# A change to a kernel

A Trainium2 kernel in raw Bass. Each change is traced through the code before it is run; then its result is given, and at the end why.

## The inputs

From the reference program:

~~~python
kernel_name = 'mk_vit_tower_d1_tok_img768_r4_6ebbcb'
~~~

The reference program's inputs, by name, type and shape:

~~~text
x: float32 [32, 3, 96, 96]
L0_tok_W: float32 [192, 768]
L0_tok_b: float32 [192]
L0_attn_w_norm1: float32 [192]
L0_attn_W_in: float32 [384, 192]
L0_attn_W_gate: float32 [384, 192]
L0_attn_W_xproj: float32 [128, 384]
L0_attn_W_dt: float32 [384, 96]
L0_attn_b_dt: float32 [384]
L0_attn_A_log: float32 [384, 16]
L0_attn_D_skip: float32 [384]
L0_attn_W_out: float32 [192, 384]
L0_attn_w_ffn_norm: float32 [192]
L0_attn_W_up: float32 [512, 192]
L0_attn_W_gate_ffn: float32 [512, 192]
L0_attn_W_down: float32 [192, 512]
L0_ffn_scale: float32 [192]
L0_ffn_gate_w: float32 [16, 192]
L0_ffn_gate_b: float32 [16]
L0_ffn_w1: float32 [16, 192, 384]
L0_ffn_b1: float32 [16, 384]
L0_ffn_w2: float32 [16, 192, 192]
L0_ffn_b2: float32 [16, 192]
~~~

## The kernel

This version passes the check below. Parts that the changes do not touch are left out, as marked.

~~~python
from contextlib import ExitStack
import numpy as np
import concourse.bass as bass
import concourse.mybir as mybir
F32 = mybir.dt.float32
F32R = mybir.dt.float32r
ALU = mybir.AluOpType
ACT = mybir.ActivationFunctionType
AX = mybir.AxisListType
P = 128
IMAGES, TOKENS_PER_IMAGE = 32, 36
CHUNK_IMAGES = 8
CHUNKS = IMAGES // CHUNK_IMAGES
T = CHUNK_IMAGES * TOKENS_PER_IMAGE
PATCH_DIM, HIDDEN, INNER, STATES, DT_RANK, FFN_DIM = 768, 192, 384, 16, 96, 512
REST = HIDDEN - P
EXPERTS, TOP_K, EXPERT_DIM = 16, 4, 192
KP = PATCH_DIM // P
NJ = INNER // P
# ... lines 20 to 22 left out
PAIRS = EXPERTS // 2
UNITS = 3 * PAIRS
PAIR_COLS = 6 * P
LIMIT, ALPHA = 7.0, 1.702
PAD_LOGIT = -3.0e38
MIX_ROWS = 32 + EXPERTS
DOWNS = 3 * (UNITS // 2)
CUTS = (4, 7, 7, 7, 7)
NC = len(CUTS)
TOKENS = tuple(n * TOKENS_PER_IMAGE for n in CUTS)
BEGIN = tuple(sum(TOKENS[:c]) for c in range(NC))
TM = max(TOKENS)
HM = TM // 2
# ... lines 36 to 39 left out
FILL_SLOTS, A_SLOTS, STATE_SLOTS, READ_SLOTS = 2, 3, 3, 3
# ... lines 41 to 51 left out
        self.sem, self.per_cut, self.unit = semaphore, per_cut, unit
    def at(self, cut, k):
        return (cut * self.per_cut + k) * self.unit
def stored_pieces(c):
    out, at, end = [], BEGIN[c], BEGIN[c] + TOKENS[c]
    while at < end:
        chunk, first = divmod(at, T)
        n = min(T - first, end - at)
        out.append((at - BEGIN[c], chunk, first, n))
# ... lines 61 to 73 left out
    turns += [[("xproj", 0), ("dt_in", 0)], [("bc_copy", 0), ("bc_high", 0)],
              [("bc_low", 0), ("delta", 0), ("delta_abs", 0)], [("delta_max", 0)], [("delta", 1), ("delta_abs", 1)],
              [("delta_max", 1), ("delta_exp", 0), ("factor", 0)]]
    for k in range(FACTORS):
        turns.append([("poly", k)] + ([("factor", k + 1)] if k + 1 < FACTORS else []))
    return turns + [[("log1p", 0), ("drive", 0)]]
def c_turns():
    return [[("c_spread", p), ("c_copy", p)] for p in range(C_PAIRS)]
def after_scan():
    turns = [[("outproj", 0)], [("outproj", 1)], [("y1_add", 0), ("square2", 0)], [("variance2", 0)],
             [("roots2", 0), ("power2", 0)], [("diagonal2", 0)], [("spread2", 0)], [("scale2", 0)]]
    for k in range(NF):
        turns += [[("ffn_up", k), ("ffn_tanh", k)], [("ffn_product", k)]]
    return turns + [[("down", 0)], [("down", 1)], [("h1", 0)], [("mean3", 0)], [("center3", 0), ("square3", 0)],
                    [("variance3", 0)], [("roots3", 0), ("power3", 0)], [("diagonal3", 0)], [("spread3", 0)],
                    [("scale3", 0), ("t_high", 0)], [("t_low", 0)]]
def expert_turns():
    unit_turns = []
# ... lines 92 to 102 stand in the diff
    out, downs, ready = [], 0, []
    for n, turn in enumerate(turns):
        out.append(list(turn))
        for step, un in turn:
            if step == "x_scale" and un % 2:
                ready += [(n + 2, 3 * (un // 2) + k) for k in range(3)]
        room = 2 if len(ready) > 3 else 1
        while ready and room and ready[0][0] <= n:
            out[-1].append(("x_down", ready.pop(0)[1]))
            downs += 1
            room -= 1
    while ready:
        out.append([("x_down", ready.pop(0)[1])])
        downs += 1
    assert downs == DOWNS
    return out + [[("x_finish", 0)]]
def of_cut(c, turns):
    return [[(c, *step) for step in turn] for turn in turns]
def schedule():
    out = []
    splits = [(0, "split_w1", n) for n in range(2 * PAIRS)]
    before, after, experts = [], [], []
# ... lines 125 to 128 left out
    def follow():
# ... lines 130 to 135 left out
        if step == "t_low":
# ... lines 137 to 179 left out
    last = NC - 1
    out += [(last, "collect", SCAN_STEPS - 2), (last, "collect", SCAN_STEPS - 1), (last, "y", NJ - 1)]
    after += of_cut(last, after_scan())
# ... lines 183 to 190 left out
def vit_tower(nc, patches, embed_w, in_w, in_w_rest, xproj_w, dt_w, out_w, ffn_w, ffn_w_rest,
# ... lines 192 to 195 left out
    with ExitStack() as ctx:
        def sb(name, shape, dt=F32):
            return ctx.enter_context(nc.sbuf_tensor(name, shape, dt))
        def bank(name, n=1):
            return ctx.enter_context(nc.psum_tensor(name, [P, n, 512], F32))
        def signal(name, per_cut, unit=1):
            return Signal(ctx.enter_context(nc.semaphore(name)), per_cut, unit)
        w_embed = sb("w_embed", [P, KP, 2 * P])
        w_in = sb("w_in", [P, 2, INNER])
        w_in_rest = sb("w_in_rest", [P, 2, INNER])
        w_xproj = sb("w_xproj", [P, NJ, P])
        w_dt = sb("w_dt", [DT_RANK, INNER])
        w_out = sb("w_out", [P, NJ, 2 * P])
        w_ffn = sb("w_ffn", [P, 2, FFN_DIM])
        w_ffn_rest = sb("w_ffn_rest", [P, 2, FFN_DIM])
        w_down = sb("w_down", [P, NF, 2 * P])
        w_router = sb("w_router", [P, EXPERTS])
        w_router_rest = sb("w_router_rest", [P, EXPERTS])
        b_router = sb("b_router", [HM, EXPERTS])
        w2 = sb("w2", [P, UNITS, HIDDEN])
        b2 = sb("b2", [P, 2 * P])
        vec = sb("vec", [P, vectors.shape[1]])
        decay = sb("decay", [P, NJ, STATES])
        pick_state = sb("pick_state", [P, 2, P], F32R)
        mean_ones = sb("mean_ones", [P, P])
        mean_rest = sb("mean_rest", [P, P])
        ident = sb("ident", [P, P])
        ones = sb("ones", [HM, P])
        after_wait = sb("after_wait", [HM, 1])
        minus_half = sb("minus_half", [HM, 2 * ROW_TILES])
        shifts = sb("shifts", [P, FACTORS])
        at, first = {}, 0
        for name, n in (("embed_b", 2), ("norm1", 2), ("norm2", 2), ("norm3", 2), ("dt_b", NJ),
                        ("skip", NJ), ("b1_gate", UNITS), ("b1_linear", UNITS)):
            at[name] = first
            first += n
        def col(name, k):
            return vec[:, at[name] + k:at[name] + k + 1]
        h0s = sb("h0s", [P, 3, 2, TM])
        y1s = sb("y1s", [P, 3, 2, TM])
        zs = sb("zs", [P, 2, NJ, TM])
        dts = sb("dts", [P, 2, NJ, TM])
        us = sb("us", [P, 2, NJ, TM])
        bc_parts = sb("bc_parts", [P, 2, TM], F32R)
        c_all = sb("c_all", [P, STATES, TM])
        x_patch = sb("x_patch", [P, KP, TM])
# ... lines 242 to 244 left out
        roots_1 = sb("roots_1", [HM, 2, 2 * ROW_TILES])
        diag_1 = sb("diag_1", [HM, 2 * ROW_TILES, HM])
# ... lines 247 to 258 left out
        roots_2 = sb("roots_2", [HM, 2, 2 * ROW_TILES])
        diag_2 = sb("diag_2", [HM, 2 * ROW_TILES, HM])
# ... lines 261 to 265 left out
        t_high = sb("t_high", [P, 2, TM], F32R)
        t_low = sb("t_low", [P, 2, TM], F32R)
        base = sb("base", [P, 2, TM])
        logits = sb("logits", [HM, ROW_TILES, EXPERTS + 4])
        replaced = sb("replaced", [HM, ROW_TILES, EXPERTS + 4])
        top8 = sb("top8", [HM, ROW_TILES, 8])
        top4 = sb("top4", [HM, ROW_TILES, 8])
        route = sb("route", [HM, ROW_TILES, EXPERTS])
        chosen = sb("chosen", [HM, ROW_TILES, EXPERTS])
        route_sum = sb("route_sum", [HM, 2, ROW_TILES])
        mix_w = sb("mix_w", [P, TM])
        mix_half = sb("mix_half", [EXPERTS, TM])
        route_rows = sb("route_rows", [P, ROUTE_SLOTS, TM])
        hid = sb("hid", [P, HID_TILES, TM])
        result = sb("result", [P, 2 * TM])
        HALF = PAIR_COLS // 2
        w1 = sb("w1", [P, 2, 3, PAIR_COLS], F32R)
        scratch = sb("scratch", [P, max(9 * TM, 3 * 2 * HALF)])
# ... lines 284 to 291 stand in the diff
        post = bank("post")[:, 0, :]
        gate_up = bank("gate_up")[:, 0, :]
        linear_up = bank("linear_up")[:, 0, :]
        sums = bank("sums")[:, 0, :]
        mix_rows = [nc.dram_tensor(f"mix_rows{k}", [EXPERTS, TM], F32).ap() for k in range(2)]
        w1_store = nc.dram_tensor("w1_store", [PAIRS, P, 3, PAIR_COLS], F32).ap()
        first_tiles = [signal(f"first_tiles{n}", 0) for n in range(EMBED_PARTS)]
        load_embed = signal("load_embed", 0)
        load_ssm = signal("load_ssm", 0)
        decay_turned = signal("decay_turned", 0)
        load_decay = signal("load_decay", 0)
        load_late = signal("load_late", 0)
        constants = signal("constants", 0)
        rows_zeroed = signal("rows_zeroed", 0)
        in_halved = signal("in_halved", 0)
        bias_raised = signal("bias_raised", 0)
# ... lines 308 to 365 left out
        h1_ready = signal("h1_ready", 1)
        pe_mean3 = signal("pe_mean3", 1)
        is_centered3 = signal("is_centered3", 1)
        base_scaled = signal("base_scaled", 1)
        base_ready = signal("base_ready", 1)
        t_ready = signal("t_ready", 2)
        t_high_ready = signal("t_high_ready", 1)
        t_low_ready = signal("t_low_ready", 1)
        pe_logits = signal("pe_logits", 1)
        route_steps = signal("route_steps", 10)
        route_exp = signal("route_exp", 1)
        pe_mix = signal("pe_mix", 1)
        mix_copied = signal("mix_copied", 1)
        mix_halved = signal("mix_halved", 1)
        mix_kept = signal("mix_kept", 1, 16)
        route_in = [signal(f"route_in{k}", UNITS // ROUTE_SLOTS, 32) for k in range(ROUTE_SLOTS)]
# ... lines 382 to 390 stand in the diff
        hid_ready = signal("hid_ready", UNITS)
        pe_hid = signal("pe_hid", UNITS // 2)
        result_part = signal("result_part", 3)
        stored = signal("stored", 0)
        block = ctx.enter_context(nc.Block())
        def run(steps):
            for c, step, i in ORDER:
                if step in steps:
                    steps[step](c, i)
        raw_decay = result[:, 2 * P:2 * P + NJ * GROUPS_PER_BLOCK]
        raw_state = result[0:64, 0:2 * P].rearrange("p (k n) -> p k n", k=2)
        def tok(c):
            return TOKENS[c]
        def half(bank_, c, k):
            return bank_[:, k * tok(c):(k + 1) * tok(c)]
        def both(bank_, c):
            return bank_[:, 0:2 * tok(c)].rearrange("p (k t) -> p k t", k=2)
        def pair(tile, i, c):
# ... lines 409 to 423 left out
        LATE_LOADS = ((w_out[:, :, :], out_w), (w_ffn[:, :, :], ffn_w), (w_ffn_rest[0:REST, :, :], ffn_w_rest),
                      (w_down[:, :, :], ffn_down), (w_router[:, :], router_w),
                      (w_router_rest[0:REST, :], router_w_rest),
                      (b_router[:, :], router_b.to_broadcast([HM, EXPERTS])),
                      (w2[:, :, :], expert_w2), (b2[0:EXPERTS, 0:HIDDEN], expert_b2))
        @block.sync
        def _(sp):
# ... lines 431 to 467 left out
            def x_linear(c, un):
                e = un // 3
                if un % 3 == 2 and (e + 2 < PAIRS or c + 1 < NC):
                    sp.wait_ge(pe_linear.sem, pe_linear.at(c, un + 1))
# ... lines 472 to 479 left out
            def x_scale(c, un):
                if un + ROUTE_SLOTS < UNITS:
                    sp.wait_ge(hid_ready.sem, hid_ready.at(c, un + 1))
                    load_route(c, un + ROUTE_SLOTS)
            def x_finish(c, _):
# ... lines 485 to 509 left out
            run({"split_w1": split_w1, "embedded": embedded_, "x_start": x_start, "x_scale": x_scale,
                 "x_linear": x_linear, "x_finish": x_finish})
# ... lines 512 to 514 left out
        def _(pe):
            def mm(out, lhsT, rhs, start, stop, shared=False):
                return nc.tensor.matmul(out, lhsT, rhs, start=start, stop=stop, skip_group_check=shared)
            def embed(c, part):
# ... lines 519 to 523 left out
                for k in (2 * part, 2 * part + 1):
                    for m in range(2):
                        last = mm(half(pre, c, m), w_embed[:, k, m * P:(m + 1) * P], x_patch[:, k, 0:tok(c)],
                                  k == 0 and m == 0, k == KP - 1, True)
                if part == EMBED_PARTS - 1:
                    last.then_inc(pe_embed.sem, 1)
# ... lines 530 to 541 left out
            def token_means(bank_, x, c, done):
                h = tok(c) // 2
                for i in range(ROW_TILES):
                    o = bank_[0:h, i:i + 1]
                    mm(o, x[:, 0, h * i:h * (i + 1)], mean_ones[:, 0:1], True, False)
                    last = mm(o, x[:, 1, h * i:h * (i + 1)], mean_rest[:, 0:1], False, True)
                last.then_inc(done.sem, 1)
            def spread_roots(bank_, diag, n, c, done):
                h = tok(c) // 2
                out = bank_[:, 0:n * ROW_TILES * h].rearrange("p (k t) -> p k t", t=h)
                mm(out, ones[0:h, :], diag[0:h, 0:n * ROW_TILES, 0:h], True, True).then_inc(done.sem, 1)
# ... lines 553 to 571 left out
            def xproj(c, _):
                pe.wait_ge(z_ready.sem, z_ready.at(c, NJ))
                for j in range(NJ):
                    last = mm(half(pre, c, 0), w_xproj[:, j, :], zs[:, c % 2, j, 0:tok(c)], j == 0, j == NJ - 1)
                last.then_inc(pe_xproj.sem, 1)
            def delta(c, part):
# ... lines 578 to 582 left out
                for j in ((0, 1) if part == 0 else (2,)):
                    last = mm(half(pre, c, j % 2), w_dt[:, j * P:(j + 1) * P], dt_in[:, 0:tok(c)], True, True)
                last.then_inc(pe_dt.sem, 1)
# ... lines 586 to 588 left out
            def c_spread(c, p):
# ... lines 590 to 596 left out
                for k in range(2):
                    last = pick(half(pre, c, k), 1, 2 * p + k, c)
                last.then_inc(pe_c.sem, 1)
            def fill(c, i):
# ... lines 601 to 606 left out
                for k in range(2):
                    last = pick(half(fills[:, i % FILL_SLOTS, :], c, k), 0, 2 * i % STATES + k, c)
                last.then_inc(pe_b.sem, 1)
            def collect(c, i):
# ... lines 611 to 614 left out
                for k in range(2):
                    last = mm(half(y_sum, c, 0), ident[:, :], half(read[:, i % READ_SLOTS, :], c, k),
                              r == 0 and k == 0, r == STEPS_PER_BLOCK - 1 and k == 1)
                last.then_inc(pe_y.sem, 1)
            def outproj(c, m):
# ... lines 620 to 625 left out
                for j in range(NJ):
                    last = mm(half(post, c, m), w_out[:, j, m * P:(m + 1) * P], y[:, j, 0:tok(c)],
                              j == 0, j == NJ - 1)
                if m:
                    last.then_inc(pe_out.sem, 1)
# ... lines 631 to 643 left out
            def down(c, m):
                if m == 0:
                    pe.wait_ge(ffn_ready.sem, ffn_ready.at(c, NF))
                for k in range(NF):
                    last = mm(half(post, c, m), w_down[:, k, m * P:(m + 1) * P], ffn[:, k, 0:tok(c)],
                              k == 0, k == NF - 1)
                if m:
                    last.then_inc(pe_down.sem, 1)
# ... lines 652 to 655 left out
                pe.wait_ge(squared2.sem, squared2.at(c, 2))
                token_means(post, squares2, c, pe_var2)
            def spread3(c, _):
                pe.wait_ge(root_spread2.sem, root_spread2.at(c, 2))
                spread_roots(post, diag_2, 2, c, pe_root2)
            def x_logits(c, _):
                if not c:
                    pe.wait_ge(bias_raised.sem, 1)
                else:
                    pe.wait_ge(gate_min.sem, gate_min.at(c - 1, UNITS))
                pe.wait_ge(t_ready.sem, t_ready.at(c, 2))
                h = tok(c) // 2
                for i in range(ROW_TILES):
                    o = gate_up[0:h, EXPERTS * i:EXPERTS * (i + 1)]
                    mm(o, t_in[:, 0, h * i:h * (i + 1)], w_router[:, :], True, False)
                    last = mm(o, t_in[:, 1, h * i:h * (i + 1)], w_router_rest[:, :], False, True)
# ... lines 672 to 678 stand in the diff
                    last = nc.tensor.transpose(linear_up[0:EXPERTS, h * i:h * (i + 1)], route[0:h, i, :],
                                               ident[0:h, 0:h])
                last.then_inc(pe_mix.sem, 1)
            def x_start(c, _):
                pe.wait_ge(mix_copied.sem, mix_copied.at(c, 1))
                if not c:
                    pe.wait_ge(constants.sem, 1)
                else:
                    pe.wait_ge(result_part.sem, result_part.at(c - 1, 3))
                for m in range(2):
                    mm(half(sums, c, m), b2[:, m * P:(m + 1) * P], mix_w[:, 0:tok(c)], m == 0, False, True)
            def experts_up(bank_, e, first, c):
                cols = slice(first, first + P)
                o = half(bank_, c, 0)
                w = w1[:, e % 2, :, cols]
                high, low = t_high[:, :, 0:tok(c)], t_low[:, :, 0:tok(c)]
                mm(o, w[:, 0, :], high[:, 0, :], True, False)
                mm(o, w[:, 1, :], high[:, 0, :], False, False)
                mm(o, w[:, 0, :], low[:, 0, :], False, False)
                mm(o, w[:, 2, :], high[:, 1, :], False, False)
                return mm(o, w[:, 2, :], low[:, 1, :], False, True)
            def x_gate(c, un):
                e, k = divmod(un, 3)
                if k == 0:
                    pe.wait_ge(w1_in[e % 2].sem, w1_in[e % 2].at(c, e // 2 + 1))
                if un:
                    pe.wait_ge(gate_min.sem, gate_min.at(c, un))
                else:
                    pe.wait_ge(route_steps.sem, route_steps.at(c, 1))
                    pe.wait_ge(t_high_ready.sem, t_high_ready.at(c, 1))
                    pe.wait_ge(t_low_ready.sem, t_low_ready.at(c, 1))
                experts_up(gate_up, e, 2 * k * P, c).then_inc(pe_gate.sem, 1)
# ... lines 711 to 717 stand in the diff
            def x_down(c, n):
                two, part = divmod(n, 3)
                first = 2 * two
                last_pair = two == UNITS // 2 - 1
                if part == 0:
                    pe.wait_ge(hid_ready.sem, hid_ready.at(c, first + 2))
                if part < 2:
                    un = first + part
                    mm(half(sums, c, 0), w2[:, un, 0:P], hid[:, un % HID_TILES, 0:tok(c)], False,
                       un == UNITS - 1, True)
                else:
                    for k in range(2):
                        last = mm(half(sums, c, 1)[k * REST:(k + 1) * REST, :], w2[:, first + k, P:HIDDEN],
                                  hid[:, (first + k) % HID_TILES, 0:tok(c)], False, last_pair, True)
                    last.then_inc(pe_hid.sem, 1)
            run({"embed": embed, "mean": mean, "variance": variance, "spread": spread, "inproj": inproj,
# ... lines 734 to 736 left out
                 "x_turn": x_turn, "x_start": x_start, "x_gate": x_gate, "x_linear": x_linear, "x_down": x_down})
        @block.scalar
        def _(act):
            def activate(out, in_, func, **kw):
                return nc.scalar.activation(out, in_, func, **kw)
            def embedded_(c, _):
# ... lines 743 to 745 left out
                for m in range(2):
                    activate(h0s[:, c % 3, m, 0:tok(c)], half(pre, c, m), ACT.Identity, bias=col("embed_b", m))\
                        .then_inc(embedded.sem, 1)
            def square(c, _):
                act.wait_ge(is_centered.sem, is_centered.at(c, 1))
                activate(squares[:, :, 0:tok(c)], centered[:, :, 0:tok(c)], ACT.Square).then_inc(squared.sem, 1)
                if not c:
                    act.wait_ge(decay_turned.sem, 1)
                    activate(decay_rows[:, :], post[0:NJ * GROUPS_PER_BLOCK, 0:P], ACT.Exp).then_inc(decay_exp.sem, 1)
            def gate(c, j):
                act.wait_ge(pe_in.sem, pe_in.at(c, j + 1))
                activate(gate_tanh[:, 0:tok(c)], half(pre, c, 1), ACT.Tanh, scale=0.5).then_inc(tanh_ready.sem, 1)
            def dt_in_copy(c, _):
                act.wait_ge(pe_xproj.sem, pe_xproj.at(c, 1))
                activate(dt_in[:, 0:tok(c)], half(pre, c, 0)[0:DT_RANK], ACT.Copy).then_inc(dt_in_ready.sem, 1)
            def bc_high(c, _):
# ... lines 762 to 764 left out
                activate(bc_parts[0:32, c % 2, 0:tok(c)], bc[:, 0:tok(c)], ACT.Copy).then_inc(bc_high_done.sem, 1)
            def delta_abs(c, part):
                act.wait_ge(pe_dt.sem, pe_dt.at(c, part + 1))
                for j in ((0, 1) if part == 0 else (2,)):
                    activate(sp_exp[:, j, 0:tok(c)], half(pre, c, j % 2), ACT.Abs, bias=col("dt_b", j))\
                        .then_inc(v_abs.sem, 1)
            def delta_exp(c, _):
                act.wait_ge(v_abs.sem, v_abs.at(c, NJ))
                e = sp_exp[:, :, 0:tok(c)]
                activate(e, e, ACT.Exp, scale=-1.0).then_inc(exp_ready.sem, 1)
            def factor(c, k):
# ... lines 776 to 779 left out
                activate(factors[:, k % FACTOR_SLOTS, :, 0:tok(c)], sp_exp[:, :, 0:tok(c)], ACT.Square,
                         bias=shifts[:, k:k + 1]).then_inc(factor_ready.sem, 1)
            def c_copy(c, p):
# ... lines 783 to 785 left out
                activate(c_all[:, 2 * p:2 * p + 2, 0:tok(c)], both(pre, c), ACT.Copy).then_inc(c_ready.sem, 1)
            def decay_step(c, i):
# ... lines 788 to 796 left out
                for k in range(2):
                    last = activate(over_images(half(a_bar[:, i % A_SLOTS, :], c, k)),
                                    over_images(dts[:, c % 2, j, 0:tok(c)]), ACT.Exp,
                                    scale=decay[:, j, n + k:n + k + 1])
                last.then_inc(decayed.sem, 1)
            def split_w1(_, n):
# ... lines 803 to 807 left out
                activate(w1[:, e % 2, 0, cols], w1_raw[:, n % 3, 0, :], ACT.Copy)
                activate(w1[:, e % 2, 2, cols], w1_raw[:, n % 3, 1, :], ACT.Copy).then_inc(w1_high_done.sem, 1)
            def square2(c, _):
                act.wait_ge(y1_added.sem, y1_added.at(c, 1))
                activate(squares2[:, :, 0:tok(c)], y1s[:, c % 3, :, 0:tok(c)], ACT.Square).then_inc(squared2.sem, 1)
            def ffn_tanh(c, k):
                act.wait_ge(pe_ffn.sem, pe_ffn.at(c, k + 1))
                activate(ffn_tanhs[:, 0:tok(c)], half(post, c, 0), ACT.Tanh, scale=0.5).then_inc(tanh_ready2.sem, 1)
            def square3(c, _):
                act.wait_ge(is_centered3.sem, is_centered3.at(c, 1))
                activate(squares2[:, :, 0:tok(c)], centered3[:, :, 0:tok(c)], ACT.Square).then_inc(squared2.sem, 1)
            def t_high_copy(c, _):
                if c:
                    act.wait_ge(pe_linear.sem, pe_linear.at(c - 1, UNITS))
                act.wait_ge(t_ready.sem, t_ready.at(c, 2))
                activate(t_high[:, :, 0:tok(c)], t_in[:, :, 0:tok(c)], ACT.Copy).then_inc(t_high_ready.sem, 1)
            def x_exp(c, _):
                act.wait_ge(route_steps.sem, route_steps.at(c, 6))
                r = route[0:tok(c) // 2, :, :]
                activate(r, r, ACT.Exp).then_inc(route_exp.sem, 1)
            def x_mix(c, _):
                act.wait_ge(pe_mix.sem, pe_mix.at(c, 1))
                activate(mix_w[0:EXPERTS, 0:tok(c)], half(linear_up, c, 0)[0:EXPERTS], ACT.Copy)\
                    .then_inc(mix_copied.sem, 1)
                if c:
                    act.wait_ge(mix_kept.sem, mix_kept.at(c - 1, 1))
# ... lines 834 to 845 stand in the diff
                    act.wait_ge(gate_act.sem, gate_act.at(c, un))
                activate(g_tanh[:, 0:tok(c)], g_min[un % 2][:, 0:tok(c)], ACT.Tanh, scale=ALPHA / 2)\
                    .then_inc(g_tanh_ready.sem, 1)
            act.wait_ge(load_embed.sem, 16 * len(EMBED_LOADS))
            act.wait_ge(constants.sem, 1)
# ... lines 851 to 857 stand in the diff
            def center(c, _):
                dve.wait_ge(pe_mean.sem, pe_mean.at(c, 1))
                dve.tensor_tensor(centered[:, :, 0:tok(c)], h0s[:, c % 3, :, 0:tok(c)], twice(half(pre, c, 0)),
                                  ALU.subtract).then_inc(is_centered.sem, 1)
            def raise_roots(root, bank_, ln_eps, rms_eps, c, done):
                h = tok(c) // 2
                v = bank_[0:h, 0:ROW_TILES]
                dve.tensor_scalar(root[0:h, 0, 0:ROW_TILES], v, ln_eps, None, ALU.add)
                dve.tensor_scalar(root[0:h, 0, ROW_TILES:], v, 1.0 + rms_eps, ln_eps * rms_eps, ALU.mult, ALU.add)\
                    .then_inc(done.sem, 1)
            def make_diagonal(root, diag, n, c, done):
                h, n = tok(c) // 2, n * ROW_TILES
                dve.tensor_tensor(diag[0:h, 0:n, 0:h], ident[0:h, 0:h].unsqueeze(1).to_broadcast([h, n, h]),
                                  root[0:h, 1, 0:n].unsqueeze(2).to_broadcast([h, n, h]), ALU.mult)\
                    .then_inc(done.sem, 1)
            def roots(c, _):
# ... lines 874 to 878 left out
            def scale(c, _):
                dve.wait_ge(pe_root.sem, pe_root.at(c, 1))
                for m in range(2):
                    dve.scalar_tensor_tensor(normed[:, m, 0:tok(c)], centered[:, m, 0:tok(c)], col("norm1", m),
                                             half(pre, c, 1), ALU.mult, ALU.mult).then_inc(norm_ready.sem, 1)
                    if m == 0:
                        dve.tensor_tensor(y1s[:, c % 3, :, 0:tok(c)], centered[:, :, 0:tok(c)],
                                          twice(half(pre, c, 0)), ALU.mult)
            def z_product(c, j):
                dve.wait_ge(tanh_ready.sem, tanh_ready.at(c, j + 1))
                dve.scalar_tensor_tensor(zs[:, c % 2, j, 0:tok(c)], gate_tanh[:, 0:tok(c)], 1.0, half(pre, c, 0),
                                         ALU.add, ALU.mult).then_inc(z_ready.sem, 1)
# ... lines 891 to 898 left out
            def delta_max(c, part):
                js = (0, 1) if part == 0 else (2,)
                dve.wait_ge(v_abs.sem, v_abs.at(c, js[-1] + 1))
                for j in js:
                    dve.tensor_scalar(us[:, c % 2, j, 0:tok(c)], half(pre, c, j % 2), col("dt_b", j), 0.0,
                                      ALU.add, ALU.max).then_inc(v_max.sem, 1)
            def poly(c, k):
# ... lines 906 to 909 left out
                dve.scalar_tensor_tensor(dt, factors[:, k % FACTOR_SLOTS, :, 0:tok(c)], LOG1P[k][1],
                                         dt if k else sp_exp[:, :, 0:tok(c)], ALU.add, ALU.mult)\
                    .then_inc(poly_done.sem, 1)
            def log1p(c, _):
# ... lines 914 to 916 left out
                dve.scalar_tensor_tensor(dt, dt, LOG1P_SCALE, us[:, c % 2, :, 0:tok(c)], ALU.mult, ALU.add)\
                    .then_inc(poly_done.sem, 1)
            def drive(c, _):
                if not c:
                    dve.wait_ge(poly_done.sem, poly_done.at(c, POLY_STEPS))
                    dve.tensor_tensor(us[:, c % 2, :, 0:tok(c)], dts[:, c % 2, :, 0:tok(c)], zs[:, c % 2, :, 0:tok(c)],
                                      ALU.mult).then_inc(u_ready.sem, 1)
            def drive_b(c, i):
# ... lines 925 to 929 left out
                dve.tensor_tensor(b_x, twice(us[:, c % 2, j, 0:tok(c)]), b_x, ALU.mult).then_inc(bx_ready.sem, 1)
            def advance(c, i):
# ... lines 932 to 937 left out
                dve.tensor_tensor_scan(pair(state, i, c), pair(a_bar, i, c), pair(fills, i, c), 0.0,
                                       ALU.mult, ALU.add).then_inc(scanned.sem, 1)
            def y_block(c, j):
                dve.wait_ge(pe_y.sem, pe_y.at(c, STEPS_PER_BLOCK * (j + 1)))
                dve.scalar_tensor_tensor(y[:, j, 0:tok(c)], zs[:, c % 2, j, 0:tok(c)], col("skip", j),
                                         half(y_sum, c, 0), ALU.mult, ALU.add).then_inc(y_ready.sem, 1)
            def y1_add(c, _):
                dve.wait_ge(pe_out.sem, pe_out.at(c, 1))
                y1 = y1s[:, c % 3, :, 0:tok(c)]
                dve.tensor_tensor(y1, y1, both(post, c), ALU.add).then_inc(y1_added.sem, 1)
# ... lines 948 to 953 left out
            def scale2(c, _):
                dve.wait_ge(pe_root2.sem, pe_root2.at(c, 1))
                for m in range(2):
                    dve.scalar_tensor_tensor(normed2[:, m, 0:tok(c)], y1s[:, c % 3, m, 0:tok(c)], col("norm2", m),
                                             half(post, c, 0), ALU.mult, ALU.mult).then_inc(norm_ready2.sem, 1)
            def ffn_product(c, k):
                dve.wait_ge(tanh_ready2.sem, tanh_ready2.at(c, k + 1))
                dve.scalar_tensor_tensor(ffn_gate[:, 0:tok(c)], ffn_tanhs[:, 0:tok(c)], 1.0, half(post, c, 0),
                                         ALU.add, ALU.mult).then_inc(ffn_gated.sem, 1)
                dve.wait_ge(ffn_gated.sem, ffn_gated.at(c, k + 1))
                dve.scalar_tensor_tensor(ffn[:, k, 0:tok(c)], ffn_gate[:, 0:tok(c)], 0.5, half(post, c, 1),
                                         ALU.mult, ALU.mult).then_inc(ffn_ready.sem, 1)
            def h1(c, _):
                dve.wait_ge(pe_down.sem, pe_down.at(c, 1))
                y1, h0 = y1s[:, c % 3, :, 0:tok(c)], h0s[:, c % 3, :, 0:tok(c)]
                dve.tensor_tensor(y1, y1, both(post, c), ALU.add).then_inc(y2_added.sem, 1)
                dve.wait_ge(y2_added.sem, y2_added.at(c, 1))
                dve.tensor_tensor(h0, h0, y1, ALU.add).then_inc(h1_ready.sem, 1)
# ... lines 972 to 981 left out
            def scale3(c, _):
                dve.wait_ge(pe_root2.sem, pe_root2.at(c, 2))
                for m in range(2):
                    dve.scalar_tensor_tensor(t_in[:, m, 0:tok(c)], centered3[:, m, 0:tok(c)], col("norm3", m),
                                             half(post, c, 1), ALU.mult, ALU.mult).then_inc(t_ready.sem, 1)
                dve.tensor_tensor(base[:, :, 0:tok(c)], centered3[:, :, 0:tok(c)], twice(half(post, c, 0)), ALU.mult)\
                    .then_inc(base_scaled.sem, 1)
            def t_low_rest(c, _):
                dve.wait_ge(t_high_ready.sem, t_high_ready.at(c, 1))
                dve.tensor_tensor(t_low[:, :, 0:tok(c)], t_in[:, :, 0:tok(c)], t_high[:, :, 0:tok(c)].bitcast(F32),
                                  ALU.subtract).then_inc(t_low_ready.sem, 1)
            def x_topk(c, _):
# ... lines 994 to 998 left out
                dve.tensor_tensor(scores, gate_up[0:h, 0:ROW_TILES * E].rearrange("p (i e) -> p i e", e=E),
                                  b_router[0:h, :].unsqueeze(1).to_broadcast([h, ROW_TILES, E]), ALU.add)\
# ... lines 1001 to 1003 left out
                for i in range(ROW_TILES):
                    last = dve.max(top8[0:h, i, :], logits[0:h, i, 0:E])
                last.then_inc(route_steps.sem, 1)
# ... lines 1007 to 1010 left out
                for i in range(ROW_TILES):
                    last = dve.match_replace(replaced[0:h, i, :], top4[0:h, i, :], logits[0:h, i, :], -PAD_LOGIT)
                last.then_inc(route_steps.sem, 1)
                dve.wait_ge(route_steps.sem, route_steps.at(c, 4))
                dve.tensor_tensor(chosen[0:h, :, :], replaced[0:h, :, 0:E], scores, ALU.not_equal)\
                    .then_inc(route_steps.sem, 1)
                dve.tensor_tensor(route[0:h, :, :], scores, top8[0:h, :, 0:1].to_broadcast([h, ROW_TILES, E]),
                                  ALU.subtract).then_inc(route_steps.sem, 1)
            def x_route(c, _):
                E, h = EXPERTS, tok(c) // 2
                r = route[0:h, :, :]
                dve.wait_ge(route_steps.sem, route_steps.at(c, 5))
                dve.wait_ge(route_exp.sem, route_exp.at(c, 1))
                dve.tensor_tensor(r, r, chosen[0:h, :, :], ALU.mult).then_inc(route_steps.sem, 1)
                dve.wait_ge(route_steps.sem, route_steps.at(c, 7))
                dve.reduce_sum(route_sum[0:h, 0, :], r, AX.X).then_inc(route_steps.sem, 1)
                dve.wait_ge(route_steps.sem, route_steps.at(c, 8))
                dve.reciprocal(route_sum[0:h, 1, :], route_sum[0:h, 0, :]).then_inc(route_steps.sem, 1)
                dve.wait_ge(route_steps.sem, route_steps.at(c, 9))
                dve.tensor_tensor(r, r, route_sum[0:h, 1, :].unsqueeze(2).to_broadcast([h, ROW_TILES, E]), ALU.mult)\
                    .then_inc(route_steps.sem, 1)
            def x_min(c, un):
                dve.wait_ge(pe_gate.sem, pe_gate.at(c, un + 1))
                if un >= 2:
# ... lines 1035 to 1046 stand in the diff
                    dve.wait_ge(glu_ready.sem, glu_ready.at(c, un))
                dve.scalar_tensor_tensor(g_act[:, 0:tok(c)], g_tanh[:, 0:tok(c)], 1.0, g_min[un % 2][:, 0:tok(c)],
                                         ALU.add, ALU.mult).then_inc(gate_act.sem, 1)
            def x_finish(c, _):
                n = tok(c)
                if c:
                    dve.wait_ge(stored.sem, 16 * stores_until(c - 1))
                dve.wait_ge(base_ready.sem, base_ready.at(c, 1))
                dve.wait_ge(pe_hid.sem, pe_hid.at(c, UNITS // 2))
                dve.tensor_tensor(result[:, 0:n], base[:, 0, 0:n], half(sums, c, 0), ALU.add)\
                    .then_inc(result_part.sem, 1)
                rest = result[0:REST, TM:TM + n]
                dve.tensor_tensor(rest, base[0:REST, 1, 0:n], half(sums, c, 1)[0:REST], ALU.add)\
                    .then_inc(result_part.sem, 1)
                dve.wait_ge(result_part.sem, result_part.at(c, 2))
                dve.tensor_tensor(rest, rest, half(sums, c, 1)[REST:P], ALU.add).then_inc(result_part.sem, 1)
            dve.memset(mean_rest[0:REST, :], 1 / HIDDEN)
            dve.memset(mean_rest[REST:P, :], 0.0)
            dve.memset(w_in_rest[REST:P, :, :], 0.0)
            dve.memset(pick_state[64:P, :, :].bitcast(F32), 0.0)
            dve.memset(w_ffn_rest[REST:P, :, :], 0.0)
            dve.memset(w_router_rest[REST:P, :], 0.0).then_inc(rows_zeroed.sem, 1)
            dve.wait_ge(load_embed.sem, 16 * len(EMBED_LOADS))
            dve.wait_ge(constants.sem, 1)
            run({"center": center, "roots": roots, "diagonal": diagonal, "scale": scale, "z": z_product,
                 "bc_copy": bc_copy, "bc_low": bc_low, "delta_max": delta_max, "poly": poly, "log1p": log1p,
# ... lines 1073 to 1079 stand in the diff
            def take_roots(root, n, c, done):
                h, n = tok(c) // 2, n * ROW_TILES
                pool.tensor_tensor(root[0:h, 1, 0:n], root[0:h, 0, 0:n], minus_half[0:h, 0:n], ALU.pow)\
                    .then_inc(done.sem, 1)
            def power(c, _):
                pool.wait_ge(root_raised.sem, root_raised.at(c, 1))
                take_roots(roots_1, 2, c, root_taken)
            def power2(c, _):
                pool.wait_ge(root_raised2.sem, root_raised2.at(c, 1))
                take_roots(roots_2, 1, c, root_taken2)
            def power3(c, _):
                pool.wait_ge(root_raised2.sem, root_raised2.at(c, 2))
                take_roots(roots_2, 2, c, root_taken2)
            def scale(c, _):
                if not c:
                    pool.wait_ge(load_decay.sem, 16 * NJ)
                    pool.tensor_scalar(decay[:, :, :], decay[:, :, :], -1.0, None, ALU.mult)\
                        .then_inc(decay_ready.sem, 1)
                    pool.tensor_scalar(pick_state[0:64, :, :], raw_state, 1.0, None, ALU.mult)\
# ... lines 1099 to 1110 left out
            def drive(c, _):
                if c:
                    pool.wait_ge(poly_done.sem, poly_done.at(c, POLY_STEPS))
                    pool.tensor_tensor(us[:, c % 2, :, 0:tok(c)], dts[:, c % 2, :, 0:tok(c)],
                                       zs[:, c % 2, :, 0:tok(c)], ALU.mult).then_inc(u_ready.sem, 1)
            def read_states(c, i):
                _, n = states_of(i)
                if i < STEPS_PER_BLOCK:
                    pool.wait_ge(c_ready.sem, c_ready.at(c, i + 1))
                pool.wait_ge(scanned.sem, scanned.at(c, i + 1))
                if i >= READ_SLOTS:
                    pool.wait_ge(pe_y.sem, pe_y.at(c, i - READ_SLOTS + 1))
                elif c:
                    pool.wait_ge(pe_y.sem, pe_y.at(c - 1, SCAN_STEPS - READ_SLOTS + i + 1))
                pool.tensor_tensor(by_state(pair(read, i, c)), by_state(pair(state, i, c)),
                                   c_all[:, n:n + 2, 0:tok(c)], ALU.mult).then_inc(read_out.sem, 1)
            def outproj(c, m):
                if not c and not m:
                    pool.wait_ge(load_late.sem, 16 * len(LATE_LOADS))
                    linear = vec[:, at["b1_linear"]:at["b1_linear"] + UNITS]
                    pool.tensor_scalar(linear, linear, 1.0, None, ALU.add).then_inc(bias_raised.sem, 1)
            def scale3(c, _):
                pool.wait_ge(base_scaled.sem, base_scaled.at(c, 1))
                b = base[:, :, 0:tok(c)]
# ... lines 1135 to 1145 stand in the diff
                pool.wait_ge(route_in[slot].sem, route_in[slot].at(c, un // ROUTE_SLOTS + 1))
                if un >= HID_TILES:
                    pool.wait_ge(pe_hid.sem, pe_hid.at(c, (un - HID_TILES) // 2 + 1))
                pool.tensor_tensor(hid[:, un % HID_TILES, 0:tok(c)], glu[:, 0:tok(c)], route_rows[:, slot, 0:tok(c)],
                                   ALU.mult).then_inc(hid_ready.sem, 1)
            pool.memset(ones[:, :], 1.0)
            pool.memset(minus_half[:, :], -0.5)
            for k, (shift, _) in enumerate(LOG1P):
                pool.memset(shifts[:, k:k + 1], shift)
            pool.memset(a_bar[:, :, :], 0.0)
            pool.memset(bc_parts[:, :, :].bitcast(F32), 0.0)
            pool.memset(mix_w[:, :], 0.0)
            pool.memset(b2[:, :], 0.0)
            pool.memset(logits[:, :, EXPERTS:EXPERTS + 4], PAD_LOGIT)
            pool.memset(top4[:, :, TOP_K:8], PAD_LOGIT).then_inc(constants.sem, 1)
            pool.wait_ge(constants.sem, 1)
            pool.wait_ge(load_ssm.sem, 16 * len(SSM_LOADS))
            pool.tensor_scalar(w_in[:, 0, :], w_in[:, 0, :], 0.5, None, ALU.mult)
            pool.tensor_scalar(w_in_rest[0:REST, 0, :], w_in_rest[0:REST, 0, :], 0.5, None, ALU.mult)\
                .then_inc(in_halved.sem, 1)
            run({"scale": scale, "power": power, "power2": power2, "power3": power3, "split_w1": split_w1,
                 "drive": drive, "read": read_states, "outproj": outproj, "scale3": scale3, "x_glu": x_glu,
                 "x_scale": x_scale})
# ... lines 1169 to 1172 left out
def _picks():
    unit = np.zeros((MIX_ROWS, UNITS, P), np.float32)
# ... lines 1175 to 1177 left out
    col = np.arange(P)
    for part in range(2):
        for un in range(UNITS):
            pair, k = divmod(un, 3)
            expert = 2 * pair + (k if k < 2 else col // REST)
            unit[32 * part + expert, un, col] = 0.5
        for q in range(8):
            group[64 * part + D8 * q + col // STATES, q, col] = 1
        for k in range(2):
            state[32 * part + STATES * k + col % STATES, k, col] = 1
    for q in range(4):
        total[col, q, D8 * q + col // STATES] = 1
    return unit, group, state, total
def _layout(i):
# ... lines 1192 to 1207 left out
    I = EXPERT_DIM
# ... lines 1209 to 1214 left out
    b1 = units(b1).reshape(UNITS, 2, P)
    w2 = w2.reshape(PAIRS, 2, I, HIDDEN)
    w2 = np.concatenate([w2[:, :, :P], w2[:, :, P:].reshape(PAIRS, 1, P, HIDDEN)], axis=1)
    a["expert_w2"] = w2.transpose(2, 0, 1, 3).reshape(P, UNITS, HIDDEN)
# ... lines 1219 to 1242 left out
~~~

## The check

Each version is built for the chip and then run in the instruction-level simulator with its race detector on. The run must end, and the outputs must be finite and agree with the reference within bounds. A version can fail by a data race, a semaphore race, a deadlock, NaN or inf, wrong values, a read of memory that it has not written, or a refusal by the build. The simulator fills memory that was never written with NaN and refuses most reads of bytes that still belong to an earlier tile. The race detector takes semaphore waits and drains, with what follows from them, as order. Queue order serves between TensorE's matmuls and transposes, except in the row-tile case below; on another engine it does not order a compute instruction's write after an earlier compute instruction's read, whatever the distance. It also counts as data races, when nothing orders them, two engines on one PSUM bank and 32-partition quadrant, reads included; two matmuls from different row tiles of one tiling mode into one bank and quadrant; and two Pool instructions in which different Q7 cores both read or both write the same 16 partitions, the cores being counted from each operand's start partition. A wait on an engine's compute instruction covers its earlier compute instructions. Most reads of SBUF or PSUM bytes last written under another tensor's name are refused, padding included.

## Change 1, to the kernel above

~~~diff
--- before.py
+++ after.py
@@ -92,11 +92,11 @@
     for un in range(UNITS):
         first, second = [("x_gate", un)], [("x_linear", un), ("x_min", un), ("x_tanh", un)]
         if un:
-            first += [("x_copy", un - 1), ("x_act", un - 1), ("x_clip", un - 1), ("x_glu", un - 1)]
+            first += [("x_low", un - 1), ("x_act", un - 1), ("x_glu", un - 1)]
             second += [("x_scale", un - 1)]
         unit_turns += [first, second]
     last = UNITS - 1
-    unit_turns += [[("x_copy", last), ("x_act", last), ("x_clip", last), ("x_glu", last)], [("x_scale", last)]]
+    unit_turns += [[("x_low", last), ("x_act", last), ("x_glu", last)], [("x_scale", last)]]
     turns = [[("x_logits", 0)], [("x_topk", 0)], [("x_exp", 0)] + unit_turns[0],
              [("x_route", 0), ("x_min", 0), ("x_tanh", 0)], [("x_turn", 0)], [("x_mix", 0)],
              [("x_linear", 0)], [("x_start", 0)]] + unit_turns[2:]
@@ -284,8 +284,8 @@
         w1_raw = scratch[:, 0:3 * 2 * HALF].rearrange("p (b a n) -> p b a n", b=3, a=2)
         def piece(n):
             return scratch[:, n * TM:(n + 1) * TM]
-        l_raw, g_tanh, g_act, glu = (piece(0), piece(1)), piece(2), piece(3), piece(4)
-        g_min, l_clip = (piece(5), piece(6)), (piece(7), piece(8))
+        g_tanh, g_act, glu = piece(0), piece(1), piece(2)
+        g_min, l_min = (piece(3), piece(4)), (piece(5), piece(6))
         fills = bank("fills", FILL_SLOTS)
         y_sum = bank("y_sum")[:, 0, :]
         pre = bank("pre")[:, 0, :]
@@ -382,9 +382,8 @@
         w1_in = [signal(f"w1_in{k}", PAIRS // 2, 16) for k in range(2)]
         pe_gate = signal("pe_gate", UNITS)
         pe_linear = signal("pe_linear", UNITS)
-        linear_copied = signal("linear_copied", UNITS)
         gate_min = signal("gate_min", UNITS)
-        linear_clip = signal("linear_clip", UNITS)
+        linear_min = signal("linear_min", UNITS)
         g_tanh_ready = signal("g_tanh_ready", UNITS)
         gate_act = signal("gate_act", UNITS)
         glu_ready = signal("glu_ready", UNITS)
@@ -672,7 +671,7 @@
                 last.then_inc(pe_logits.sem, 1)
             def x_turn(c, _):
                 if c:
-                    pe.wait_ge(linear_copied.sem, linear_copied.at(c - 1, UNITS))
+                    pe.wait_ge(linear_min.sem, linear_min.at(c - 1, UNITS))
                 pe.wait_ge(route_steps.sem, route_steps.at(c, 10))
                 h = tok(c) // 2
                 for i in range(ROW_TILES):
@@ -711,7 +710,7 @@
             def x_linear(c, un):
                 e, k = divmod(un, 3)
                 if un:
-                    pe.wait_ge(linear_copied.sem, linear_copied.at(c, un))
+                    pe.wait_ge(linear_min.sem, linear_min.at(c, un))
                 else:
                     pe.wait_ge(mix_copied.sem, mix_copied.at(c, 1))
                 experts_up(linear_up, e, (2 * k + 1) * P, c).then_inc(pe_linear.sem, 1)
@@ -834,12 +833,6 @@
                 act.wait_ge(mix_copied.sem, mix_copied.at(c, 1))
                 activate(mix_half[:, 0:tok(c)], mix_w[0:EXPERTS, 0:tok(c)], ACT.Copy, scale=0.5)\
                     .then_inc(mix_halved.sem, 1)
-            def x_copy(c, un):
-                act.wait_ge(pe_linear.sem, pe_linear.at(c, un + 1))
-                if un >= 2:
-                    act.wait_ge(linear_clip.sem, linear_clip.at(c, un - 1))
-                activate(l_raw[un % 2][:, 0:tok(c)], half(linear_up, c, 0), ACT.Identity, bias=col("b1_linear", un))\
-                    .then_inc(linear_copied.sem, 1)
             def x_tanh(c, un):
                 act.wait_ge(gate_min.sem, gate_min.at(c, un + 1))
                 if un:
@@ -851,7 +844,7 @@
             run({"embedded": embedded_, "square": square, "gate": gate, "dt_in": dt_in_copy, "bc_high": bc_high,
                  "delta_abs": delta_abs, "delta_exp": delta_exp, "factor": factor, "c_copy": c_copy,
                  "decay": decay_step, "split_w1": split_w1, "square2": square2, "ffn_tanh": ffn_tanh,
-                 "square3": square3, "t_high": t_high_copy, "x_exp": x_exp, "x_mix": x_mix, "x_copy": x_copy,
+                 "square3": square3, "t_high": t_high_copy, "x_exp": x_exp, "x_mix": x_mix,
                  "x_tanh": x_tanh})
         @block.vector
         def _(dve):
@@ -1035,12 +1028,12 @@
                     dve.wait_ge(gate_act.sem, gate_act.at(c, un - 1))
                 dve.tensor_scalar(g_min[un % 2][:, 0:tok(c)], half(gate_up, c, 0), col("b1_gate", un), LIMIT,
                                   ALU.add, ALU.min).then_inc(gate_min.sem, 1)
-            def x_clip(c, un):
-                dve.wait_ge(linear_copied.sem, linear_copied.at(c, un + 1))
+            def x_low(c, un):
+                dve.wait_ge(pe_linear.sem, pe_linear.at(c, un + 1))
                 if un >= 2:
                     dve.wait_ge(glu_ready.sem, glu_ready.at(c, un - 1))
-                dve.tensor_scalar(l_clip[un % 2][:, 0:tok(c)], l_raw[un % 2][:, 0:tok(c)], 1.0 + LIMIT, 1.0 - LIMIT,
-                                  ALU.min, ALU.max).then_inc(linear_clip.sem, 1)
+                dve.tensor_scalar(l_min[un % 2][:, 0:tok(c)], half(linear_up, c, 0), col("b1_linear", un),
+                                  1.0 + LIMIT, ALU.add, ALU.min).then_inc(linear_min.sem, 1)
             def x_act(c, un):
                 dve.wait_ge(g_tanh_ready.sem, g_tanh_ready.at(c, un + 1))
                 if un:
@@ -1073,7 +1066,7 @@
                  "drive": drive, "drive_b": drive_b, "advance": advance, "y": y_block, "y1_add": y1_add,
                  "roots2": roots2, "diagonal2": diagonal2, "scale2": scale2, "ffn_product": ffn_product, "h1": h1,
                  "center3": center3, "roots3": roots3, "diagonal3": diagonal3, "scale3": scale3,
-                 "t_low": t_low_rest, "x_topk": x_topk, "x_route": x_route, "x_min": x_min, "x_clip": x_clip,
+                 "t_low": t_low_rest, "x_topk": x_topk, "x_route": x_route, "x_min": x_min, "x_low": x_low,
                  "x_act": x_act, "x_finish": x_finish})
         @block.gpsimd
         def _(pool):
@@ -1135,11 +1128,11 @@
                 pool.tensor_tensor(b, b, h0s[:, c % 3, :, 0:tok(c)], ALU.add).then_inc(base_ready.sem, 1)
             def x_glu(c, un):
                 pool.wait_ge(gate_act.sem, gate_act.at(c, un + 1))
-                pool.wait_ge(linear_clip.sem, linear_clip.at(c, un + 1))
+                pool.wait_ge(linear_min.sem, linear_min.at(c, un + 1))
                 if un:
                     pool.wait_ge(hid_ready.sem, hid_ready.at(c, un))
-                pool.tensor_tensor(glu[:, 0:tok(c)], g_act[:, 0:tok(c)], l_clip[un % 2][:, 0:tok(c)], ALU.mult)\
-                    .then_inc(glu_ready.sem, 1)
+                pool.scalar_tensor_tensor(glu[:, 0:tok(c)], l_min[un % 2][:, 0:tok(c)], 1.0 - LIMIT,
+                                          g_act[:, 0:tok(c)], ALU.max, ALU.mult).then_inc(glu_ready.sem, 1)
             def x_scale(c, un):
                 slot = un % ROUTE_SLOTS
                 pool.wait_ge(glu_ready.sem, glu_ready.at(c, un + 1))
~~~

### Trace

1. The diff, hunk by hunk.
- `expert_turns`: `x_copy` and `x_clip` go. `x_low` now precedes `x_act` and `x_glu`, also in the last unit.
- Scratch: nine pieces become seven: `g_tanh` 0, `g_act` 1, `glu` 2, `g_min` 3 and 4, `l_min` 5 and 6.
- Semaphores: `linear_copied` goes and `linear_clip` becomes `linear_min`, with UNITS = 24 per cut.
- `x_turn` and `x_linear` on TensorE: the wait that frees bank `linear_up` moves to `linear_min`.
- ScalarE: the `x_copy` body and its `run` entry go.
- VectorE: `x_clip` becomes `x_low`, which reads `linear_up` and a `b1_linear` column and writes `l_min`. Its `run` entry is renamed.
- Pool: `x_glu` becomes a `scalar_tensor_tensor` with max and then mult.

2. Turn order. The code builds `[x_logits]`, `[x_topk]`, `[x_exp, x_gate 0]`, `[x_route, x_min 0, x_tanh 0]`, `[x_turn]`, `[x_mix]`, `[x_linear 0]`, `[x_start]`. Then come `[x_gate 1, x_low 0, x_act 0, x_glu 0]` and `[x_linear 1, x_min 1, x_tanh 1, x_scale 0]`. VectorE thus runs min 0, low 0, act 0, min 1, low 1, act 1, and so on to low 23, act 23, x_finish.

3. Can this order deadlock? In cut 0, `x_low 0` needs `pe_linear` 1, which needs only `mix_copied` 1 and weights. `x_linear 1` needs `linear_min` 1, which `x_low 0` gives. `x_act 0` needs `g_tanh_ready` 1, which needs `gate_min` 1.
In a middle trip, un = 10, `x_low` needs `pe_linear` 11 and `glu_ready` 9. Glu 8 needs `gate_act` 9 and `linear_min` 9, both earlier on VectorE, and `hid_ready` 8. `x_min 10` needs `gate_act` 9. At un = 23, `x_low` needs `pe_linear` 24 and `glu_ready` 22. Every wait points to an earlier step, so these trips make no cycle.

4. Semaphore counts. `x_low` increments `linear_min` once per unit, 24 per cut, from VectorE only. `linear_min.at(c, un)` is 24c + un, the completion of unit un - 1. `x_turn` in cut 1 waits for 24. The printed code has no remaining `linear_copied` or `linear_clip`.

5. Bank `linear_up`. Its users are the transposes in `x_turn`, the `x_mix` copy on ScalarE, `x_linear` and now `x_low`. Could VectorE overlap TensorE here? `pe.wait_ge(linear_min.sem, linear_min.at(c, un))` holds each next matmul until the read is complete, and `dve.wait_ge(pe_linear.sem, pe_linear.at(c, un + 1))` holds the read until the last of five matmuls. For un = 0 the wait on `mix_copied` keeps TensorE behind ScalarE. Across cuts `linear_min.at(c - 1, UNITS)` holds the transposes. The Trainium skill requires exactly such a separation per bank and quadrant; these waits give it.

6. Waits lost with `x_copy`. ScalarE lost a wait on `pe_linear` and one on `linear_clip`. Does a later ScalarE write need them? `t_high_copy` has its own `act.wait_ge(pe_linear.sem, pe_linear.at(c - 1, UNITS))`. `x_mix` waits for `pe_mix`, a TensorE instruction issued after the former `mix_w` reader `x_start`, so its completion covers that reader. `x_tanh` keeps `gate_min` and `gate_act`. No printed write loses its cover.

7. Reuse of `l_min`. Slot un % 2 is read by glu un - 2. `glu_ready.at(c, un - 1)` counts exactly that instruction. For units 0 and 1 of cut 1 there is no such wait. However, `x_finish(0)` stands at the end of cut 0's expert turns and waits for `pe_hid` 12; TensorE reached that through `hid_ready` 24, and each `x_scale` waits for its glu. That chain closes both slots.

8. Reuse of `g_tanh`, `g_act`, `glu` and `g_min`. The waits within a cut are unchanged. `x_act` waits for `glu_ready` un; glu un waits for `hid_ready` un. `g_min` units 0 and 1 of the next cut follow the same `x_finish` chain, because glu 22 and 23 wait for their `gate_act`.

9. The moved pieces lie over `w1_raw`. TM is 7 × 36 = 252 and HALF is 384, so raw buffer b covers columns 768b to 768b + 767. The last splits are n = 13 in buffer 1, 14 in buffer 2 and 15 in buffer 0. The raw area of 2304 exceeds 9 × 252 = 2268, so `scratch` keeps its size.
The new `g_min[0]` is columns 756 to 1007, where VectorE `x_min(0, 0)` now touches twelve columns of buffer 0. Can the split 15 reads still run? The old code wrote `g_tanh`, columns 504 to 755 of that same buffer half, in `x_tanh 0`, released by `gate_min` 1, which is this very `x_min`.
The chain before it is printed in part: `power3` on Pool and `t_high`/`x_exp` on ScalarE complete before `x_route` and `x_min` proceed. The lines placing the splits are left out, so this cover rests on splits standing before cut 0's tail; no printed line shows otherwise.

10. The remaining moved pieces. The new `glu` takes the old `g_tanh` columns and runs after it. `l_min` takes the old `g_min` columns 1260 to 1763, but at `x_low`, later than the corresponding `x_min`. `g_tanh` and `g_act` fill columns 0 to 503, also after `gate_min` 1. Every piece is written before its reader: `x_low` before glu by `linear_min`, and `x_act` before glu by `gate_act`.

11. Bias. Does `x_low` see `b1_linear` with its +1? In cut 0, `x_logits` waits for `bias_raised`, and `pe_linear` comes later on TensorE, so Pool's write is ordered before VectorE's read.

12. Values. Old: max(min(l + b, 8), -6) × g_act. New: min(l + b, 8) on VectorE, then max with 1.0 - 7.0 = -6 and the product on Pool. These are the same numbers.

13. Legality. `x_low` has the form of `x_min`: one PSUM input, an SBUF `[P, 1]` pointer scalar, an immediate and an fp32 SBUF output. On Pool all operands are SBUF, fp32, from partition 0, n ≤ 252, so each core keeps its own 16 partitions. Does Pool accept `scalar_tensor_tensor`? The Trainium skill does not say; it bars Pool from PSUM, which this instruction does not touch. The printed Pool code has only `tensor_tensor`, `tensor_scalar` and `memset`, so this remains a residual risk of a build refusal.

14. Weighing. Races, counts, order and values all close. The riskiest new access is the VectorE read of `linear_up` beside TensorE, closed by `pe.wait_ge(linear_min.sem, linear_min.at(c, un))`. The Pool instruction and the unseen split placement are the remaining doubts, and nothing printed turns either into a fault. The forecast is that the version passes.

Verdict before the run: it passes the check (chance of passing: 77 in 100).

### Result

The version was refused by the build.

~~~text
ValueError: I-7643: Engine Pool is invalid for TensorScalarPtr instruction. Must be DVE. A scalar_tensor_tensor runs only on the Vector engine (DVE), and the compiler refuses the program. Use nc.vector.scalar_tensor_tensor
  line 1071, in vit_tower: @block.gpsimd
  line 1159, in _: run({"scale": scale, "power": power, "power2": power2, "power3": power3, "split_w1": split_w1,
  line 398, in run: steps[step](c, i)
  line 1134, in x_glu: pool.scalar_tensor_tensor(glu[:, 0:tok(c)], l_min[un % 2][:, 0:tok(c)], 1.0 - LIMIT,
~~~

## Trying a fix

The build refuses `pool.scalar_tensor_tensor` in `x_glu`, line 1134: this TensorScalarPtr form must run on DVE. Step 13 left that open as a doubt. The change set it off by turning Pool's `tensor_tensor` into a fused max and product. No other printed Pool step uses this form. A repair has to run max(l_min, -6) × g_act on a legal engine and keep the fusion, so `x_glu` moves to VectorE. A Pool `tensor_scalar` followed by `tensor_tensor` would need one more instruction and a semaphore between them. The three waits move along: `gate_act` and `linear_min` order VectorE's own writes before the read, and `hid_ready.at(c, un)` holds the overwrite of `glu` until Pool's previous `x_scale` has read it. Both `run` tables must follow.

~~~diff
--- before.py
+++ after.py
@@ -1041,4 +1041,11 @@
                 dve.scalar_tensor_tensor(g_act[:, 0:tok(c)], g_tanh[:, 0:tok(c)], 1.0, g_min[un % 2][:, 0:tok(c)],
                                          ALU.add, ALU.mult).then_inc(gate_act.sem, 1)
+            def x_glu(c, un):
+                dve.wait_ge(gate_act.sem, gate_act.at(c, un + 1))
+                dve.wait_ge(linear_min.sem, linear_min.at(c, un + 1))
+                if un:
+                    dve.wait_ge(hid_ready.sem, hid_ready.at(c, un))
+                dve.scalar_tensor_tensor(glu[:, 0:tok(c)], l_min[un % 2][:, 0:tok(c)], 1.0 - LIMIT,
+                                         g_act[:, 0:tok(c)], ALU.max, ALU.mult).then_inc(glu_ready.sem, 1)
             def x_finish(c, _):
                 n = tok(c)
@@ -1068,5 +1075,5 @@
                  "center3": center3, "roots3": roots3, "diagonal3": diagonal3, "scale3": scale3,
                  "t_low": t_low_rest, "x_topk": x_topk, "x_route": x_route, "x_min": x_min, "x_low": x_low,
-                 "x_act": x_act, "x_finish": x_finish})
+                 "x_act": x_act, "x_glu": x_glu, "x_finish": x_finish})
         @block.gpsimd
         def _(pool):
@@ -1127,11 +1134,4 @@
                 b = base[:, :, 0:tok(c)]
                 pool.tensor_tensor(b, b, h0s[:, c % 3, :, 0:tok(c)], ALU.add).then_inc(base_ready.sem, 1)
-            def x_glu(c, un):
-                pool.wait_ge(gate_act.sem, gate_act.at(c, un + 1))
-                pool.wait_ge(linear_min.sem, linear_min.at(c, un + 1))
-                if un:
-                    pool.wait_ge(hid_ready.sem, hid_ready.at(c, un))
-                pool.scalar_tensor_tensor(glu[:, 0:tok(c)], l_min[un % 2][:, 0:tok(c)], 1.0 - LIMIT,
-                                          g_act[:, 0:tok(c)], ALU.max, ALU.mult).then_inc(glu_ready.sem, 1)
             def x_scale(c, un):
                 slot = un % ROUTE_SLOTS
@@ -1158,5 +1158,5 @@
                 .then_inc(in_halved.sem, 1)
             run({"scale": scale, "power": power, "power2": power2, "power3": power3, "split_w1": split_w1,
-                 "drive": drive, "read": read_states, "outproj": outproj, "scale3": scale3, "x_glu": x_glu,
+                 "drive": drive, "read": read_states, "outproj": outproj, "scale3": scale3,
                  "x_scale": x_scale})
 def _twice(w):
~~~

The refused instruction is gone from Pool, and VectorE already uses this form with an immediate. `glu_ready` still rises once per unit, and Pool's `x_scale` waits for it. VectorE's new wait on `hid_ready` points to `x_scale` of the previous unit, in an earlier turn, so no cycle arises. `x_finish` still closes all pieces across cuts. The remaining risk is a scratch overlap with `w1_raw` in cut 0 that the build refusal hid; the version should likely pass. Chance of passing: 80 in 100.

The patched version passed the check.

The pass confirms that the build accepts the moved `x_glu` and that the split placement left open in the forecast raised no race; the patched version was not run on a chip. It cures the fault for the check and keeps the dropped copy and the fused clip, but takes the product off Pool and gives it to VectorE. The moved `linear_min` wait adds no order, since `gate_act` already covers `x_low`.

## Why change 1 failed

The deciding rule comes from the build's message: it ties this opcode to the Vector engine, whatever the shapes, operand memory or semaphore counts. Before the change, VectorE clipped both sides in `x_clip`, so Pool's `x_glu` needed only a plain `tensor_tensor` product, a form that the build accepts there. Joining the lower clip to that product in one instruction put a one-scalar, two-tensor form on Pool.

On a chip. The build refuses this version, so no program exists and nothing reaches a chip.

The trace in hindsight. Step 13 reached the deciding place and left it as "a residual risk of a build refusal". Step 14 forecast a pass because "nothing printed turns either into a fault". That forecast is the false step: the absence of a stated prohibition was taken as near-permission.

The printed code gave a warning: each printed `scalar_tensor_tensor` of the first kernel is issued by `dve`, while Pool's printed arithmetic is only `tensor_tensor` and `tensor_scalar`. That is evidence and not proof; the refusal itself needs the builder's engine rule.

Step 9 rightly said that the order of the splits rested on left-out lines. The patched version keeps the scratch pieces of change 1 and passes, so that placement holds there. Its pass also bears out the counts and values of `x_low`, while the waits of `x_glu` were tested only on VectorE, not on Pool as steps 3 and 8 traced them.

To carry over. When a change gives an engine an instruction kind that the passing kernel is not seen to issue on that engine, check the engine against the opcode before tracing waits; `scalar_tensor_tensor` on Pool is refused by the build.
